# A change to a kernel

A Trainium2 kernel in raw Bass. Each change is traced through the code before it is run; then its result is given, and at the end why.

## The inputs

From the reference program:

~~~python
kernel_name = 'mk_rec_standalone_d1_rec_r8_047c03'
~~~

The reference program's inputs, by name, type and shape:

~~~text
r_dense: float32 [512, 13]
r_sparse: int32 [512, 26]
L0_rec_tables: float32 [26, 1250, 32]
L0_rec_lin_sparse_w: float32 [26, 1250]
L0_rec_lin_dense_w: float32 [13]
L0_rec_conv1_w: float32 [128, 676]
L0_rec_conv1_b: float32 [128]
L0_rec_conv2_w: float32 [128, 1664]
L0_rec_conv2_b: float32 [128]
L0_rec_cin_w: float32 [128, 1]
L0_rec_cin_b: float32 [1]
L0_rec_W1: float32 [845, 1024]
L0_rec_b1: float32 [1024]
L0_rec_W2: float32 [1024, 512]
L0_rec_b2: float32 [512]
L0_rec_W3: float32 [512, 256]
L0_rec_b3: float32 [256]
L0_rec_deep_w: float32 [256, 1]
L0_rec_deep_b: float32 [1]
L0_rec_bias: float32 [1]
~~~

## The kernel

This version passes the check below.

~~~python
from contextlib import ExitStack
import concourse.bass as bass
from concourse import mybir
F32 = mybir.dt.float32
F32R = mybir.dt.float32r
I32 = mybir.dt.int32
U32 = mybir.dt.uint32
ALU = mybir.AluOpType
ACT = mybir.ActivationFunctionType
AX = mybir.AxisListType
P = 128
B, M, V, E, ND = 512, 26, 1250, 32, 13
ROW = E + 1
HALF = 64
CH = 512
CB = CH // E
PB = 2 * CB
NPAIR = B // PB
GM = P // CB
NG = M // GM
ML = M - NG * GM
GJ = 1 + 2 * NG
NPR = M * (M + 1) // 2
UT = 3
UK = NPR // UT
T2 = M * HALF // P
XLO = 32
XK = XLO + M
D1, D2, D3 = 1024, 512, 256
K1, K2, K3 = 7, D1 // P, D2 // P
K1_LAST = ML * E + ND
WP = 1024
DENSE_AT = 96
RX = 3
SQR = 4
GSEM = 4
RING = 3
RP = 4
SUMS_IN = ({1: (1, 0), 2: (1, 1), 3: (1, 2)},
           {0: (1, 0), 1: (1, 1), 2: (1, 2), 5: (2, 0)},
           {0: (1, 1), 1: (1, 2), 5: (2, 0)})
L1_IN = ({4: 0, 5: 1}, {3: 0, 4: 1}, {2: 0, 3: 1})
X_LOW_AT, TURN_AT = (12, 9, 7), (11, 11, 9)
LOW_AT = (3, 5, 7)
WARM = 60
PIECE_AT = 8
C_B1, C_B2, C_B3, C_DEEP, C_CB1, C_CB2, C_CIN1, C_CIN2, C_AUX, C_END = 0, 8, 12, 14, 16, 17, 18, 20, 22, 23
SMALL_AT = 0
IND_AT = SMALL_AT + C_END
W1A_AT = IND_AT + 3 * PB
W1B_AT = W1A_AT + UT * P
FIX_AT = W1B_AT + UT * P
SEL1_AT = FIX_AT + UT * M
CONST = SEL1_AT + NPR
def build(nc, idx, table, dense_t, const, w2, mlp1, mlp2, mlp3, sel2, out):
    with ExitStack() as ctx:
        top = [nc.sbuf_base]
        def space(n):
            at = (top[0] + 63) // 64 * 64
            top[0] = at + n
            assert top[0] <= nc.sbuf_usable_end, top[0]
            return at
        def sb(name, shape, dt=F32, at=None):
            n = 4
            for k in shape[1:]:
                n *= k
            return nc.alloc_sbuf_tensor_at(name, shape, dt, offset=space(n) if at is None else at)
        def ps(name, shape, dt=F32):
            return ctx.enter_context(nc.psum_tensor(name, shape, dt))
        def sem(name):
            return ctx.enter_context(nc.semaphore(name))
        const_sb = sb("const_sb", [P, CONST])
        small_sb = const_sb[:, SMALL_AT:IND_AT]
        ind_sb = const_sb[:, IND_AT:W1A_AT].rearrange("p (k b) -> p k b", b=PB)
        w1a_sb = const_sb[0:UK, W1A_AT:W1B_AT].rearrange("p (u o) -> p u o", u=UT)
        w1b_sb = const_sb[0:UK, W1B_AT:FIX_AT].rearrange("p (u o) -> p u o", u=UT)
        fix_sb = const_sb[0:UK, FIX_AT:SEL1_AT].rearrange("p (u m) -> p u m", u=UT)
        sel1_f = const_sb[:, SEL1_AT:CONST].rearrange("p (u k) -> p u k", u=UT)
        aux = sb("aux", [P, B])
        lin = sb("lin", [P, NPAIR, 2])
        lin16 = sb("lin16", [NPAIR, PB])
        lin_row = sb("lin_row", [1, B])
        row_sb = sb("row_sb", [1, B])
        fold = sb("fold", [P, 2, NPAIR, CB])
        m1_hi = sb("m1_hi", [P, K1, D1], F32R)
        m1_lo = sb("m1_lo", [P, K1, D1], F32R)
        wpiece = [sb(f"wpiece{k}", [P, WP]) for k in range(2)]
        res1 = [sb(f"res1_{k}", [P, CH]) for k in range(2)]
        res2 = [sb(f"res2_{k}", [P, CH]) for k in range(2)]
        at_a = space((6 + 6 + SQR) * CH * 4)
        sq_hi = sb("sq_hi", [P, UT, 2, CH], F32R, at_a)
        sq_lo = sb("sq_lo", [P, UT, 2, CH], F32R, at_a + 6 * CH * 4)
        sq = sb("sq", [P, SQR, CH], F32, at_a + 12 * CH * 4)
        xt_hi = sb("xt_hi", [P, K1, B], F32R, at_a)
        xt_lo = sb("xt_lo", [P, K1, B], F32R, at_a + K1 * B * 4)
        at_c = space(0)
        xk = [sb(f"xk{k}", [P, 2, CH]) for k in range(2)]
        at_prod = space(0)
        prod = [sb(f"prod{k}", [P, 2, CH]) for k in range(RP)]
        raw = [sb(f"raw{k}", [P, CH]) for k in range(RX)]
        x = [sb(f"x{k}", [P, CH], F32R) for k in range(RX)]
        w1_hi = sb("w1_hi", [UK, UT, P], F32R)
        w1_lo = sb("w1_lo", [UK, UT, P], F32R)
        w2_sb = sb("w2_sb", [P, T2, HALF])
        sel1_sb = sb("sel1_sb", [P, UT, UK], F32R)
        sel2_sb = sb("sel2_sb", [P, T2, P], F32R)
        emb = sb("emb", [P, NPAIR, GJ, ROW])
        xt = sb("xt", [P, K1, B])
        idx_sb = sb("idx_sb", [P, 2, NPAIR, GJ], I32)
        wrap = sb("wrap", [P, NPAIR, GJ])
        inside = sb("inside", [P, NPAIR, GJ])
        clamped = sb("clamped", [P, NPAIR, GJ])
        rows = sb("rows", [P, NPAIR, GJ], U32)
        end_c = top[0]
        sel2_f = sb("sel2_f", [P, T2, P], F32, at_prod)
        top[0] = at_c
        m2_hi = sb("m2_hi", [P, K2, D2], F32R)
        m2_lo = sb("m2_lo", [P, K2, D2], F32R)
        m3_hi = sb("m3_hi", [P, K3, D3], F32R)
        m3_lo = sb("m3_lo", [P, K3, D3], F32R)
        h1_hi = sb("h1_hi", [P, K2, B], F32R)
        h1_lo = sb("h1_lo", [P, K2, B], F32R)
        hf = [sb(f"hf{k}", [P, B]) for k in range(2)]
        h3 = sb("h3", [P, 2, B])
        top[0] = max(top[0], end_c)
        h2_hi, h2_lo = xt_hi, xt_lo
        ring = [ps(f"ring{k}", [P, 2, CH]) for k in range(RING)]
        l1out = ps("l1out", [P, CH])
        l2out = ps("l2out", [P, CH])
        row_ps = l2out
        idx_in, const_in, w2_in = sem("idx_in"), sem("const_in"), sem("w2_in")
        sel_in, dense_in = sem("sel_in"), sem("dense_in")
        piece_in = [sem("piece_in0"), sem("piece_in1")]
        piece_hi, piece_lo = sem("piece_hi"), sem("piece_lo")
        idx_step, zeroed, raw_zero = sem("idx_step"), sem("zeroed"), sem("raw_zero")
        rows_in = [sem(f"rows_in{k}") for k in range(GSEM)]
        raw_in = [sem(f"raw_in{k}") for k in range(RX)]
        sel_done = sem("sel_done")
        w1_step, fix_done = sem("w1_step"), sem("fix_done")
        x_hi_done, x_lo_done = sem("x_hi_done"), sem("x_lo_done")
        sums_done, hi_done, lo_done = sem("sums_done"), sem("hi_done"), sem("lo_done")
        l1_done, l1_read, xk_ready = sem("l1_done"), sem("l1_read"), sem("xk_ready")
        spread_done, prod_done, main_done = sem("spread_done"), sem("prod_done"), sem("main_done")
        l2_read, fold1_done, fold2_done = sem("l2_read"), sem("fold1_done"), sem("fold2_done")
        turned, xt_hi_done, xt_lo_done = sem("turned"), sem("xt_hi_done"), sem("xt_lo_done")
        lin_step, lin_done, lin_copied, lin_in = sem("lin_step"), sem("lin_done"), sem("lin_copied"), sem("lin_in")
        mlp_done, tanh_done = sem("mlp_done"), sem("tanh_done")
        h_hi_done, h_lo_done = sem("h_hi_done"), sem("h_lo_done")
        row_done, row_read, out_done = sem("row_done"), sem("row_read"), sem("out_done")
        NTILE = NPAIR * T2
        PIECES = K1 + K2 // 2 + 1
        ROWS = 16 * GJ
        RAW = 16 * 2 * (NG + ML)
        MLP_BANKS = [l1out[:, :], ring[0][:, 0, :]]
        MT = [D1 // P, D2 // P, D3 // P]
        HT = sum(MT)
        def piece(k):
            if k < K1:
                n = P if k < K1 - 1 else K1_LAST
                return (wpiece[k % 2][0:n, :], mlp1[k * P:k * P + n, :], m1_hi[0:n, k, :], m1_lo[0:n, k, :])
            if k < PIECES - 1:
                j = 2 * (k - K1)
                return (wpiece[k % 2][:, :].rearrange("p (k n) -> p k n", k=2),
                        mlp2[j * P:(j + 2) * P, :].rearrange("(k p) n -> p k n", p=P),
                        m2_hi[:, j:j + 2, :], m2_lo[:, j:j + 2, :])
            return (wpiece[k % 2][:, :].rearrange("p (k n) -> p k n", k=K3),
                    mlp3.rearrange("(k p) n -> p k n", p=P), m3_hi[:, :, :], m3_lo[:, :, :])
        GROUPS = [(2 * g, 2 * g + 1) for g in range(T2 // 2)] + [(T2 - 1,)]
        slot_of, freed_by = {}, {}
        def sums_in(i, g):
            ahead, u = SUMS_IN[min(i, 2)].get(g, (0, 0))
            return (i + ahead, u) if ahead and i + ahead < NPAIR else None
        def enter(entry, order=[]):
            slot_of[entry] = len(order) % RING
            freed_by[entry] = order[-RING] if len(order) >= RING else None
            order.append(entry)
        for u in range(UT):
            enter(("sums", 0, u))
        for t in GROUPS[0]:
            enter(("spread", t))
        for i in range(NPAIR):
            for g in range(len(GROUPS)):
                ahead = [T2 * i + t for t in GROUPS[g + 1]] if g + 1 < len(GROUPS) else \
                    [T2 * (i + 1) + t for t in GROUPS[0]]
                for r in ahead:
                    if r < NTILE:
                        enter(("spread", r))
                if sums_in(i, g):
                    enter(("sums",) + sums_in(i, g))
        def l1_bank(i, c):
            return l2out if (i, c) == (0, 1) else l1out
        def sums_bank(i, u):
            return ring[slot_of["sums", i, u]]
        def spread_bank(r):
            return ring[slot_of["spread", r]]
        def lay_out_half(eng, i, c):
            s, at = i % RX, HALF * c
            for g in range(NG):
                eng.dma_start(raw[s][at + g * GM:at + (g + 1) * GM, :], emb[:, i, 1 + NG * c + g, 0:E])\
                   .then_inc(raw_in[s], 16)
            for q in range(ML):
                n = q * 2 * CB + c * CB
                eng.dma_start(raw[s][at + NG * GM + q:at + NG * GM + q + 1, :],
                              emb[n:n + CB, i, 0, 0:E]).then_inc(raw_in[s], 16)
        block = ctx.enter_context(nc.Block())
        @block.sync
        def _(sp):
            def load_piece(k):
                if k >= 2:
                    sp.wait_ge(piece_lo, k - 1)
                dst, src, _, _ = piece(k)
                sp.dma_start(dst, src).then_inc(piece_in[k % 2], 16)
            def lay_out(i):
                s = i % RX
                sp.wait_ge(rows_in[i % GSEM], ROWS * (i // GSEM + 1))
                if i < RX:
                    sp.wait_ge(raw_zero, i + 1)
                else:
                    sp.wait_ge(x_lo_done, 2 * (i - RX + 1))
                for c in range(2 if i else 1):
                    lay_out_half(sp, i, c)
            sp.dma_start(idx_sb[:, :, :, :], idx).then_inc(idx_in, 16)
            sp.dma_start(const_sb[:, :], const).then_inc(const_in, 16)
            sp.dma_start(sel2_f[:, :, :], sel2).then_inc(sel_in, 16)
            sp.dma_start(w2_sb[:, :, :], w2).then_inc(w2_in, 16)
            for i in range(RX):
                lay_out(i)
            sp.wait_ge(zeroed, 1)
            sp.dma_start(aux[DENSE_AT:DENSE_AT + ND, :], dense_t).then_inc(dense_in, 16)
            sp.dma_start(xt[ML * E:K1_LAST, K1 - 1, :], dense_t).then_inc(dense_in, 16)
            for i in range(NPAIR):
                if i + RX < NPAIR:
                    lay_out(i + RX)
                if 0 <= i - PIECE_AT + 2 < K1:
                    load_piece(i - PIECE_AT + 2)
            for k in range(K1, PIECES):
                load_piece(k)
            sp.wait_ge(lin_copied, 1)
            sp.dma_start(lin_row[:, :], lin16[:, :]).then_inc(lin_in, 16)
            sp.wait_ge(row_read, 1)
            sp.dma_start(out.rearrange("(a b) -> a b", a=1), row_sb[:, :]).then_inc(out_done, 16)
            sp.wait_ge(out_done, 16)
        @block.gpsimd
        def _(pool):
            def gather(i):
                if i:
                    pool.wait_ge(raw_in[(i - 1) % RX], RAW * ((i - 1) // RX + 1))
                if i >= GSEM:
                    pool.wait_ge(rows_in[i % GSEM], ROWS * (i // GSEM))
                for j in range(GJ):
                    n = ML * 2 * CB if j == 0 else P
                    pool.indirect_dma_start(
                        out=emb[0:n, i, j, :], out_offset=None, in_=table,
                        in_offset=bass.IndirectOffsetOnAxis(ap=rows[0:n, i, j:j + 1], axis=0),
                    ).then_inc(rows_in[i % GSEM], 16)
            def low(i, u):
                for c in range(2):
                    s = 2 * (UT * i + u) + c
                    pool.wait_ge(hi_done, s + 1)
                    if i == 2 and u == 0 and c == 0:
                        pool.wait_ge(lo_done, s)
                    nc.gpsimd.tensor_tensor(sq_lo[0:UK, u, c, :], sq[0:UK, s % SQR, :],
                                            sq_hi[0:UK, u, c, :].bitcast(F32), ALU.subtract).then_inc(lo_done, 1)
            def split_piece(k):
                src, _, hi, lo = piece(k)
                pool.wait_ge(piece_in[k % 2], 16 * (k // 2 + 1))
                nc.gpsimd.tensor_copy(hi, src).then_inc(piece_hi, 1)
                pool.wait_ge(piece_hi, k + 1)
                nc.gpsimd.tensor_tensor(lo, src, hi.bitcast(F32), ALU.subtract).then_inc(piece_lo, 1)
            for k in range(RX):
                nc.gpsimd.memset(raw[k][:, :], 0.0).then_inc(raw_zero, 1)
            pool.wait_ge(idx_step, 5)
            for i in range(RX):
                gather(i)
            for i in range(NPAIR):
                if 0 < i < NPAIR - 1:
                    for u in range(0 if i == 1 else 1, UT):
                        low(i + 1, u)
                if i + RX < NPAIR:
                    gather(i + RX)
                if 0 <= i - PIECE_AT < K1:
                    split_piece(i - PIECE_AT)
                if 0 < i < NPAIR - 2:
                    low(i + 2, 0)
            for k in range(K1):
                n = P if k < K1 - 1 else K1_LAST
                pool.wait_ge(xt_hi_done, k + 1)
                nc.gpsimd.tensor_tensor(xt_lo[0:n, k, :], xt[0:n, k, :], xt_hi[0:n, k, :].bitcast(F32),
                                        ALU.subtract).then_inc(xt_lo_done, 1)
            pool.wait_ge(main_done, NTILE)
            pool.wait_ge(lin_done, 1)
            for k in range(K1, PIECES):
                split_piece(k)
        @block.tensor
        def _(pe):
            def slot_free(*entry):
                last = freed_by[entry]
                if last is None:
                    return
                if last[0] == "spread":
                    pe.wait_ge(prod_done, last[1] + 1)
                else:
                    pe.wait_ge(hi_done, 2 * (UT * last[1] + last[2]) + 2)
            def sums_of(i, u):
                if u == 0:
                    pe.wait_ge(x_lo_done, 2 * (i + 1))
                slot_free("sums", i, u)
                for c in range(2):
                    at = HALF * c
                    mm = nc.tensor.matmul(sums_bank(i, u)[0:UK, c, :], sel1_sb[at:at + XK, u, :],
                                          x[i % RX][at:at + XK, :], start=True, stop=True)
                mm.then_inc(sums_done, 1)
            def layer1(i, c):
                if i:
                    pe.wait_ge(l1_read, 2 * i + c)
                for u in range(UT):
                    pe.wait_ge(lo_done, 2 * (UT * i + u) + c + 1)
                    for k, (w, s) in enumerate(((w1_hi, sq_hi), (w1_lo, sq_hi), (w1_hi, sq_lo))):
                        mm = nc.tensor.matmul(l1_bank(i, c)[:, :], w[:, u, :], s[0:UK, u, c, :],
                                              start=(u == 0 and k == 0), stop=(u == UT - 1 and k == 2))
                mm.then_inc(l1_done, 1)
            def spread_tile(r):
                i, t = r // T2, r % T2
                if t == 0:
                    pe.wait_ge(x_lo_done, 2 * (i + 1))
                slot_free("spread", r)
                for c in range(2):
                    at = HALF * c
                    mm = nc.tensor.matmul(spread_bank(r)[:, c, :], sel2_sb[at:at + XK, t, :],
                                          x[i % RX][at:at + XK, :], start=True, stop=True)
                mm.then_inc(spread_done, 1)
            def main(r):
                i, t = r // T2, r % T2
                if t == 0 and i == 0:
                    pe.wait_ge(l1_read, 2)
                elif t == 0:
                    pe.wait_ge(l2_read, i)
                pe.wait_ge(prod_done, r + 1)
                for c in range(2):
                    mm = nc.tensor.matmul(l2out[c * HALF:(c + 1) * HALF, :], w2_sb[:, t, :], prod[r % RP][:, c, :],
                                          start=(t == 0), stop=(t == T2 - 1))
                mm.then_inc(main_done, 1)
            pe.wait_ge(const_in, 16)
            pe.wait_ge(w1_step, 2)
            for u in range(UT):
                mm = nc.tensor.matmul(l1out[0:M, 0:P], fix_sb[:, u, :], w1a_sb[:, u, :],
                                      start=(u == 0), stop=(u == UT - 1))
            mm.then_inc(fix_done, 1)
            pe.wait_ge(sel_done, 1)
            for k in range(WARM):
                nc.tensor.matmul(l2out[0:UK, 0:2 * UK], sel1_sb[:, 0, :], sel1_sb[:, 0:2, :].rearrange("p u k -> p (u k)"),
                                 start=True, stop=True)
            for u in range(UT):
                sums_of(0, u)
            pe.wait_ge(sel_done, 2)
            spread_tile(0)
            spread_tile(1)
            pe.wait_ge(w1_step, 5)
            layer1(0, 0)
            layer1(0, 1)
            pe.wait_ge(w2_in, 16)
            for i in range(NPAIR):
                for g, tiles_now in enumerate(GROUPS):
                    if g + 1 < len(GROUPS):
                        for t in GROUPS[g + 1]:
                            spread_tile(T2 * i + t)
                    elif i + 1 < NPAIR:
                        for t in GROUPS[0]:
                            spread_tile(T2 * (i + 1) + t)
                    if sums_in(i, g):
                        sums_of(*sums_in(i, g))
                    for t in tiles_now:
                        main(T2 * i + t)
                    if g in L1_IN[min(i, 2)] and i + 1 < NPAIR:
                        layer1(i + 1, L1_IN[min(i, 2)][g])
            pe.wait_ge(lin_step, 1)
            for c in range(2):
                nc.tensor.matmul(ring[1][0:NPAIR, 1, 0:PB], lin[:, :, c], ind_sb[:, c, :], start=(c == 0), stop=False)
            nc.tensor.matmul(ring[1][0:NPAIR, 1, 0:PB], emb[0:ML * PB, :, 0, E], ind_sb[0:ML * PB, 2, :],
                             start=False, stop=True).then_inc(lin_done, 1)
            pe.wait_ge(xt_lo_done, K1)
            n = 0
            for layer, (hi, lo, kt, xh, xl) in enumerate((
                    (m1_hi, m1_lo, K1, xt_hi, xt_lo), (m2_hi, m2_lo, K2, h1_hi, h1_lo),
                    (m3_hi, m3_lo, K3, h2_hi, h2_lo))):
                before = sum(MT[:layer])
                pe.wait_ge(piece_lo, (K1, PIECES - 1, PIECES)[layer])
                for mt in range(MT[layer]):
                    if n >= 2:
                        pe.wait_ge(tanh_done, n - 1)
                    for k in range(kt):
                        if layer and mt == 0:
                            pe.wait_ge(h_lo_done, before - kt + k + 1)
                        r = K1_LAST if layer == 0 and k == K1 - 1 else P
                        for j, (w, h) in enumerate(((hi, xh), (lo, xh), (hi, xl))):
                            mm = nc.tensor.matmul(MLP_BANKS[n % 2], w[0:r, k, mt * P:(mt + 1) * P],
                                                  h[0:r, k, :], start=(k == 0 and j == 0),
                                                  stop=(k == kt - 1 and j == 2))
                    mm.then_inc(mlp_done, 1)
                    n += 1
                if layer == 0:
                    pe.wait_ge(fold1_done, NPAIR)
                    pe.wait_ge(fold2_done, NPAIR)
                    pe.wait_ge(dense_in, 32)
                    pe.wait_ge(l2_read, NPAIR)
                    nc.tensor.matmul(row_ps[0:1, :], small_sb[:, C_AUX:C_AUX + 1], aux[:, :], start=True, stop=False)
                    by_c = row_ps[0:1, :].rearrange("p (i c b) -> p c i b", c=2, b=CB)
                    for k, col in enumerate((C_CIN1, C_CIN2)):
                        for c in range(2):
                            nc.tensor.matmul(by_c[:, c], small_sb[:, col + c:col + c + 1],
                                             fold[:, k, :, :], start=False, stop=False, skip_group_check=True)
            for k in range(D3 // P):
                pe.wait_ge(tanh_done, HT - D3 // P + k + 1)
                mm = nc.tensor.matmul(row_ps[0:1, :], small_sb[:, C_DEEP + k:C_DEEP + k + 1], h3[:, k, :],
                                      start=False, stop=(k == D3 // P - 1))
            mm.then_inc(row_done, 1)
        @block.scalar
        def _(act):
            def x_high(i):
                act.wait_ge(raw_in[i % RX], RAW * (i // RX + 1))
                if i < RX:
                    act.wait_ge(zeroed, 2 + i)
                else:
                    act.wait_ge(spread_done, T2 * (i - RX + 1))
                nc.scalar.activation(x[i % RX][0:DENSE_AT, :], raw[i % RX][0:DENSE_AT, :], ACT.Copy)\
                  .then_inc(x_hi_done, 1)
            def squares(i, u):
                act.wait_ge(sums_done, UT * i + u + 1)
                if i and u == 0:
                    act.wait_ge(l1_done, 2 * i)
                for c in range(2):
                    s = 2 * (UT * i + u) + c
                    if s >= SQR:
                        act.wait_ge(lo_done, s - SQR + 1)
                    nc.scalar.activation(sq[0:UK, s % SQR, :], sums_bank(i, u)[0:UK, c, :], ACT.Square)
                    nc.scalar.activation(sq_hi[0:UK, u, c, :], sums_bank(i, u)[0:UK, c, :], ACT.Square).then_inc(hi_done, 1)
            def sigmoid(i, c):
                bank = l1_bank(i, c)
                act.wait_ge(l1_done, 2 * i + c + 1)
                if c == 0 and i >= 2:
                    act.wait_ge(prod_done, T2 * (i - 1))
                    act.wait_ge(fold1_done, i - 1)
                for q in range(2):
                    nc.scalar.activation(xk[i % 2][q * HALF:(q + 1) * HALF, c, :], bank[0:HALF, :], ACT.Sigmoid,
                                         bias=small_sb[0:HALF, C_CB1:C_CB1 + 1]).then_inc(xk_ready, 1)
                nc.scalar.activation(res1[i % 2][c * HALF:(c + 1) * HALF, :], bank[HALF:P, :], ACT.Sigmoid,
                                     bias=small_sb[HALF:P, C_CB1:C_CB1 + 1]).then_inc(l1_read, 1)
            def sigmoid2(i):
                act.wait_ge(main_done, T2 * (i + 1))
                if i >= 2:
                    act.wait_ge(fold2_done, i - 1)
                nc.scalar.activation(res2[i % 2][:, :], l2out[:, :], ACT.Sigmoid,
                                     bias=small_sb[:, C_CB2:C_CB2 + 1]).then_inc(l2_read, 1)
            act.wait_ge(zeroed, 1)
            nc.scalar.activation(row_sb[0:1, 0:1], aux[0:1, 0:1], ACT.Sigmoid)
            act.wait_ge(const_in, 16)
            nc.scalar.activation(sel1_sb[:, :, :], sel1_f[:, :, :], ACT.Copy).then_inc(sel_done, 1)
            act.wait_ge(sel_in, 16)
            nc.scalar.activation(sel2_sb[:, :, :], sel2_f[:, :, :], ACT.Copy).then_inc(sel_done, 1)
            act.wait_ge(rows_in[0], ROWS)
            act.wait_ge(raw_zero, 1)
            lay_out_half(act, 0, 1)
            x_high(0)
            act.wait_ge(w1_step, 5)
            for u in range(UT):
                squares(0, u)
            act.wait_ge(sel_done, 2)
            sigmoid(0, 0)
            sigmoid(0, 1)
            x_high(1)
            for u in range(UT):
                squares(1, u)
            sigmoid(1, 0)
            x_high(2)
            sigmoid(1, 1)
            for i in range(1, NPAIR):
                sigmoid2(i - 1)
                if i + 1 < NPAIR:
                    for u in range(0 if i == 1 else 1, UT):
                        squares(i + 1, u)
                if i + 2 < NPAIR:
                    x_high(i + 2)
                if i + 1 < NPAIR:
                    sigmoid(i + 1, 0)
                    sigmoid(i + 1, 1)
                if i + 2 < NPAIR:
                    squares(i + 2, 0)
            act.wait_ge(l1_done, 2 * NPAIR)
            act.wait_ge(lo_done, 2 * UT * NPAIR)
            act.wait_ge(turned, 2 * NPAIR)
            act.wait_ge(dense_in, 32)
            for k in range(K1):
                n = P if k < K1 - 1 else K1_LAST
                nc.scalar.activation(xt_hi[0:n, k, :], xt[0:n, k, :], ACT.Copy).then_inc(xt_hi_done, 1)
            sigmoid2(NPAIR - 1)
            act.wait_ge(lin_done, 1)
            nc.scalar.activation(lin16[:, :], ring[1][0:NPAIR, 1, 0:PB], ACT.Copy).then_inc(lin_copied, 1)
            n = 0
            for layer, bias in enumerate((C_B1, C_B2, C_B3)):
                for mt in range(MT[layer]):
                    act.wait_ge(mlp_done, n + 1)
                    if layer < 2 and n >= 2:
                        act.wait_ge(h_lo_done, n - 1)
                    dst = hf[n % 2][:, :] if layer < 2 else h3[:, mt, :]
                    nc.scalar.activation(dst, MLP_BANKS[n % 2], ACT.Tanh,
                                         bias=small_sb[:, bias + mt:bias + mt + 1]).then_inc(tanh_done, 1)
                    n += 1
        @block.vector
        def _(dve):
            def x_low(i):
                dve.wait_ge(x_hi_done, i + 1)
                for c in range(2):
                    at = HALF * c
                    nc.vector.tensor_tensor(x[i % RX][at + XLO:at + XK, :], raw[i % RX][at:at + M, :],
                                            x[i % RX][at:at + M, :].bitcast(F32), ALU.subtract).then_inc(x_lo_done, 1)
            def fold1_of(i):
                dve.wait_ge(l1_read, 2 * (i + 1))
                nc.vector.tensor_reduce(fold[:, 0, i, :], res1[i % 2][:, :].rearrange("p (b d) -> p b d", d=E),
                                        AX.X, ALU.add).then_inc(fold1_done, 1)
            def fold2_of(i):
                dve.wait_ge(l2_read, i + 1)
                nc.vector.tensor_reduce(fold[:, 1, i, :], res2[i % 2][:, :].rearrange("p (b d) -> p b d", d=E),
                                        AX.X, ALU.add).then_inc(fold2_done, 1)
            def low(i, u):
                for c in range(2):
                    s = 2 * (UT * i + u) + c
                    dve.wait_ge(hi_done, s + 1)
                    nc.vector.tensor_tensor(sq_lo[0:UK, u, c, :], sq[0:UK, s % SQR, :],
                                            sq_hi[0:UK, u, c, :].bitcast(F32), ALU.subtract).then_inc(lo_done, 1)
            def turn(i):
                dve.wait_ge(rows_in[i % GSEM], ROWS * (i // GSEM + 1))
                at = i * PB
                nc.vector.transpose(xt[:, 0:2 * NG, at:at + PB].rearrange("p k (c b) -> p c k b", c=2),
                                    emb[:, i, 1:GJ, 0:E].rearrange("p (c g) e -> p c g e", c=2)).then_inc(turned, 1)
                nc.vector.transpose(xt[0:ML * E, K1 - 1, at:at + PB], emb[0:ML * PB, i, 0, 0:E]).then_inc(turned, 1)
            dve.wait_ge(idx_in, 16)
            nc.vector.tensor_scalar(wrap[:, :, :], idx_sb[:, 0, :, :], 0.0, float(V), ALU.is_lt, ALU.mult)\
              .then_inc(idx_step, 1)
            dve.wait_ge(idx_step, 1)
            nc.vector.tensor_tensor(inside[:, :, :], idx_sb[:, 0, :, :], wrap[:, :, :], ALU.add).then_inc(idx_step, 1)
            dve.wait_ge(idx_step, 2)
            nc.vector.tensor_scalar(clamped[:, :, :], inside[:, :, :], 0.0, float(V - 1), ALU.max, ALU.min)\
              .then_inc(idx_step, 1)
            dve.wait_ge(idx_step, 3)
            nc.vector.tensor_tensor(rows[:, :, :], clamped[:, :, :], idx_sb[:, 1, :, :], ALU.add).then_inc(idx_step, 2)
            nc.vector.memset(aux[:, :], 1.0).then_inc(zeroed, 1)
            for k in range(RX):
                nc.vector.memset(x[k][:, :].bitcast(F32), 0.0).then_inc(zeroed, 1)
            dve.wait_ge(const_in, 16)
            nc.vector.tensor_tensor(w1b_sb[:, :, :], w1a_sb[:, :, :], w1b_sb[:, :, :], ALU.add).then_inc(w1_step, 1)
            dve.wait_ge(w1_step, 1)
            nc.vector.tensor_scalar(w1a_sb[:, :, :], w1b_sb[:, :, :], 0.5, None, ALU.mult).then_inc(w1_step, 1)
            dve.wait_ge(fix_done, 1)
            nc.vector.tensor_copy(w1a_sb[0:M, 0, :], l1out[0:M, 0:P]).then_inc(w1_step, 1)
            dve.wait_ge(w1_step, 3)
            nc.vector.tensor_copy(w1_hi[:, :, :], w1a_sb[:, :, :]).then_inc(w1_step, 1)
            dve.wait_ge(w1_step, 4)
            nc.vector.tensor_tensor(w1_lo[:, :, :], w1a_sb[:, :, :], w1_hi[:, :, :].bitcast(F32),
                                    ALU.subtract).then_inc(w1_step, 1)
            x_low(0)
            for u in range(UT):
                low(0, u)
            x_low(1)
            for i in range(NPAIR):
                for t in range(T2):
                    r = i * T2 + t
                    dve.wait_ge(spread_done, r + 1)
                    if t == 0:
                        dve.wait_ge(xk_ready, 4 * (i + 1))
                    if r >= RP:
                        dve.wait_ge(main_done, r - RP + 1)
                    nc.vector.tensor_tensor(prod[r % RP][:, :, :].rearrange("p c n -> p (c n)"),
                                            spread_bank(r)[:, :, :].rearrange("p c n -> p (c n)"),
                                            xk[i % 2][:, :, :].rearrange("p c n -> p (c n)"),
                                            ALU.mult).then_inc(prod_done, 1)
                    if t == 1 and i < 2:
                        fold1_of(i)
                    if i == 0 and t in LOW_AT:
                        low(1, LOW_AT.index(t))
                    if t == X_LOW_AT[min(i, 2)] and i + 2 < NPAIR:
                        x_low(i + 2)
                    if t == (0 if i == NPAIR - 1 else TURN_AT[min(i, 2)]):
                        turn(i)
                    if t == TURN_AT[min(i, 2)] and i:
                        fold2_of(i - 1)
                    if t == T2 - 1 and 0 < i < NPAIR - 1:
                        fold1_of(i + 1)
            nc.vector.tensor_reduce(lin[:, :, :], emb[:, :, 1:GJ, E].rearrange("p i (c g) -> p i c g", c=2),
                                    AX.X, ALU.add).then_inc(lin_step, 1)
            fold2_of(NPAIR - 1)
            dve.wait_ge(lin_step, 1)
            dve.wait_ge(lin_done, 1)
            n = 0
            for layer, (hi, lo) in enumerate(((h1_hi, h1_lo), (h2_hi, h2_lo))):
                for mt in range(MT[layer]):
                    dve.wait_ge(tanh_done, n + 1)
                    if layer and mt == 0:
                        dve.wait_ge(mlp_done, MT[0])
                    nc.vector.tensor_copy(hi[:, mt, :], hf[n % 2][:, :]).then_inc(h_hi_done, 1)
                    dve.wait_ge(h_hi_done, n + 1)
                    nc.vector.tensor_tensor(lo[:, mt, :], hf[n % 2][:, :], hi[:, mt, :].bitcast(F32),
                                            ALU.subtract).then_inc(h_lo_done, 1)
                    n += 1
            dve.wait_ge(row_done, 1)
            dve.wait_ge(lin_in, 16)
            nc.vector.tensor_tensor(row_sb[:, :], row_ps[0:1, :], lin_row[:, :], ALU.add).then_inc(row_read, 1)
def kernel(r_dense, r_sparse, L0_rec_tables, L0_rec_lin_sparse_w, L0_rec_lin_dense_w, L0_rec_conv1_w,
           L0_rec_conv1_b, L0_rec_conv2_w, L0_rec_conv2_b, L0_rec_cin_w, L0_rec_cin_b, L0_rec_W1, L0_rec_b1,
           L0_rec_W2, L0_rec_b2, L0_rec_W3, L0_rec_b3, L0_rec_deep_w, L0_rec_deep_b, L0_rec_bias):
    import numpy as np
    import concourse.bacc as bacc
    from concourse.bass_utils import run_bass_kernel_spmd
    a = np.asarray
    f32 = np.float32
    first = np.array([m for m in range(M)] + [m for m in range(M) for n in range(m + 1, M)])
    second = np.array([m for m in range(M)] + [n for m in range(M) for n in range(m + 1, M)])
    tiles = lambda w: np.ascontiguousarray(w.reshape(UT, UK, -1).transpose(1, 0, 2))
    conv1 = a(L0_rec_conv1_w).reshape(P, M, M)
    conv2 = a(L0_rec_conv2_w)[HALF:].reshape(HALF, HALF, T2, 2)
    pair_of = np.arange(NPR)
    sel1 = np.zeros((P, NPR), f32)
    sel2 = np.zeros((P, T2, 2, HALF), f32)
    for at in (0, XLO, HALF, HALF + XLO):
        sel1[at + first, pair_of] = 1
        sel1[at + second, pair_of] = 1
        for m in range(M):
            sel2[at + m, m // 2, m % 2, :] = 1
    fix = np.zeros((NPR, M), f32)
    fix[pair_of, first] = -1
    fix[pair_of, second] = -1
    fix[np.arange(M), np.arange(M)] = 1
    p = np.arange(P)
    feature = np.zeros((P, GJ), np.int32)
    batch = np.zeros((P, GJ), np.int32)
    feature[:ML * PB, 0] = NG * GM + p[:ML * PB] // PB
    batch[:ML * PB, 0] = p[:ML * PB] % PB
    for c in range(2):
        for g in range(NG):
            feature[:, 1 + NG * c + g] = g * GM + p // CB
            batch[:, 1 + NG * c + g] = c * CB + p % CB
    at = np.arange(NPAIR)[None, :, None] * PB + batch[:, None, :]
    idx = a(r_sparse)[at, np.broadcast_to(feature[:, None, :], at.shape)]
    ind = np.zeros((P, 3, PB), f32)
    for c in range(2):
        ind[p, c, c * CB + p % CB] = 1
    ind[p[:ML * PB], 2, p[:ML * PB] % PB] = 1
    small = np.zeros((P, C_END), f32)
    small[:, C_B1:C_B2] = a(L0_rec_b1).reshape(-1, P).T
    small[:, C_B2:C_B3] = a(L0_rec_b2).reshape(-1, P).T
    small[:, C_B3:C_DEEP] = a(L0_rec_b3).reshape(-1, P).T
    small[:, C_DEEP:C_CB1] = a(L0_rec_deep_w).reshape(-1, P).T
    small[:, C_CB1] = a(L0_rec_conv1_b)
    for j in range(2):
        small[j * HALF:(j + 1) * HALF, C_CB2] = a(L0_rec_conv2_b)[HALF:]
        small[j * HALF:(j + 1) * HALF, C_CIN1 + j] = a(L0_rec_cin_w)[:HALF, 0]
        small[j * HALF:(j + 1) * HALF, C_CIN2 + j] = a(L0_rec_cin_w)[HALF:, 0]
    small[0, C_AUX], small[1, C_AUX], small[2, C_AUX] = a(L0_rec_cin_b)[0], a(L0_rec_deep_b)[0], a(L0_rec_bias)[0]
    small[DENSE_AT:DENSE_AT + ND, C_AUX] = a(L0_rec_lin_dense_w)
    w1 = a(L0_rec_W1)
    mlp1 = np.zeros((K1, P, D1), f32)
    for k in range(2 * NG):
        for q in range(4):
            m = GM * (k // 2) + 2 * q + k % 2
            mlp1[k, q * E:(q + 1) * E] = w1[m * E:(m + 1) * E]
    mlp1[K1 - 1, :K1_LAST] = w1[NG * GM * E:]
    base = np.broadcast_to(feature[:, None, :] * V, idx.shape)
    rowwise = lambda w: tiles(w).reshape(UK, -1)
    const = np.zeros((P, CONST), f32)
    const[:, SMALL_AT:IND_AT] = small
    const[:, IND_AT:W1A_AT] = ind.reshape(P, -1)
    const[:UK, W1A_AT:W1B_AT] = rowwise(conv1[:, first, second].T)
    const[:UK, W1B_AT:FIX_AT] = rowwise(conv1[:, second, first].T)
    const[:UK, FIX_AT:SEL1_AT] = rowwise(fix)
    const[:, SEL1_AT:CONST] = sel1
    arrays = {
        "idx": np.ascontiguousarray(np.stack([idx, base], axis=1).astype(np.int32)),
        "table": np.concatenate([a(L0_rec_tables), a(L0_rec_lin_sparse_w)[:, :, None]], axis=2).reshape(M * V, ROW),
        "dense_t": np.ascontiguousarray(a(r_dense).T),
        "const": const,
        "w2": np.ascontiguousarray(conv2.transpose(3, 1, 2, 0).reshape(P, T2, HALF)),
        "mlp1": mlp1.reshape(K1 * P, D1), "mlp2": a(L0_rec_W2), "mlp3": a(L0_rec_W3),
        "sel2": np.ascontiguousarray(sel2.reshape(P, T2, P)),
    }
    nc = bacc.Bacc("TRN2", target_bir_lowering=False, num_devices=1)
    args = {k: nc.dram_tensor(f"in_{k}", v.shape, mybir.dt.from_np(v.dtype), kind="ExternalInput").ap()
            for k, v in arrays.items()}
    out = nc.dram_tensor("out_row", (B,), F32, kind="ExternalOutput").ap()
    build(nc, out=out, **args)
    r = run_bass_kernel_spmd(nc, [{f"in_{k}": v for k, v in arrays.items()}], core_ids=[0])
    return r.results[0]["out_row"]
~~~

## The check

Each version is built for the chip and then run in the instruction-level simulator with its race detector on. The run must end, and the outputs must be finite and agree with the reference within bounds. A version can fail by a data race, a semaphore race, a deadlock, NaN or inf, wrong values, a read of memory that it has not written, or a refusal by the build. The simulator fills memory that was never written with NaN and refuses most reads of bytes that still belong to an earlier tile.

## Change 1, to the kernel above

~~~diff
--- before.py
+++ after.py
@@ -35,13 +35,18 @@
 SQR = 4
 GSEM = 4
 RING = 3
-RP = 4
-SUMS_IN = ({1: (1, 0), 2: (1, 1), 3: (1, 2)},
-           {0: (1, 0), 1: (1, 1), 2: (1, 2), 5: (2, 0)},
-           {0: (1, 1), 1: (1, 2), 5: (2, 0)})
-L1_IN = ({4: 0, 5: 1}, {3: 0, 4: 1}, {2: 0, 3: 1})
-X_LOW_AT, TURN_AT = (12, 9, 7), (11, 11, 9)
-LOW_AT = (3, 5, 7)
+RP = 3
+COPIED = (2, 3, 6, 7, 10, 11)
+SPREAD = tuple(t for t in range(T2) if t not in COPIED)
+NC, NS = len(COPIED), len(SPREAD)
+RC = 4
+GROUPS = ((0, 1, 2, 3), (4, 5, 6, 7), (8, 9, 10, 11), (12,))
+SUMS_IN = ({1: ((1, 0), (1, 1)), 2: ((1, 2),)},
+           {0: ((1, 0), (1, 1)), 1: ((1, 2),), 3: ((2, 0), (2, 1))},
+           {0: ((1, 2),), 2: ((2, 0),), 3: ((2, 1),)})
+L1_IN = ({2: 0, 3: 1}, {1: 0, 2: 1}, {0: 0, 1: 1})
+X_LOW_AT, TURN_AT = (12, 7, 4), (11, 9, 8)
+LOW_AT = (5, 7, 9)
 WARM = 60
 PIECE_AT = 8
 C_B1, C_B2, C_B3, C_DEEP, C_CB1, C_CB2, C_CIN1, C_CIN2, C_AUX, C_END = 0, 8, 12, 14, 16, 17, 18, 20, 22, 23
@@ -76,6 +81,8 @@
         w1b_sb = const_sb[0:UK, W1B_AT:FIX_AT].rearrange("p (u o) -> p u o", u=UT)
         fix_sb = const_sb[0:UK, FIX_AT:SEL1_AT].rearrange("p (u m) -> p u m", u=UT)
         sel1_f = const_sb[:, SEL1_AT:CONST].rearrange("p (u k) -> p u k", u=UT)
+        assert (CONST - W1A_AT) * 4 >= 2 * CH * 4 + 60
+        at_last = (top[0] - (CONST - W1A_AT) * 4 + 63) // 64 * 64
         aux = sb("aux", [P, B])
         lin = sb("lin", [P, NPAIR, 2])
         lin16 = sb("lin16", [NPAIR, PB])
@@ -97,6 +104,7 @@
         xk = [sb(f"xk{k}", [P, 2, CH]) for k in range(2)]
         at_prod = space(0)
         prod = [sb(f"prod{k}", [P, 2, CH]) for k in range(RP)]
+        copied = [sb(f"copied{k}", [P, 2, CH]) for k in range(RC - 1)]
         raw = [sb(f"raw{k}", [P, CH]) for k in range(RX)]
         x = [sb(f"x{k}", [P, CH], F32R) for k in range(RX)]
         w1_hi = sb("w1_hi", [UK, UT, P], F32R)
@@ -111,6 +119,7 @@
         inside = sb("inside", [P, NPAIR, GJ])
         clamped = sb("clamped", [P, NPAIR, GJ])
         rows = sb("rows", [P, NPAIR, GJ], U32)
+        copied.append(sb(f"copied{RC - 1}", [P, 2, CH], F32, at_last))
         end_c = top[0]
         sel2_f = sb("sel2_f", [P, T2, P], F32, at_prod)
         top[0] = at_c
@@ -135,6 +144,7 @@
         idx_step, zeroed, raw_zero = sem("idx_step"), sem("zeroed"), sem("raw_zero")
         rows_in = [sem(f"rows_in{k}") for k in range(GSEM)]
         raw_in = [sem(f"raw_in{k}") for k in range(RX)]
+        copy_in = [sem(f"copy_in{k}") for k in range(RC)]
         sel_done = sem("sel_done")
         w1_step, fix_done = sem("w1_step"), sem("fix_done")
         x_hi_done, x_lo_done = sem("x_hi_done"), sem("x_lo_done")
@@ -165,28 +175,39 @@
                         m2_hi[:, j:j + 2, :], m2_lo[:, j:j + 2, :])
             return (wpiece[k % 2][:, :].rearrange("p (k n) -> p k n", k=K3),
                     mlp3.rearrange("(k p) n -> p k n", p=P), m3_hi[:, :, :], m3_lo[:, :, :])
-        GROUPS = [(2 * g, 2 * g + 1) for g in range(T2 // 2)] + [(T2 - 1,)]
         slot_of, freed_by = {}, {}
         def sums_in(i, g):
-            ahead, u = SUMS_IN[min(i, 2)].get(g, (0, 0))
-            return (i + ahead, u) if ahead and i + ahead < NPAIR else None
+            return [(i + ahead, u) for ahead, u in SUMS_IN[min(i, 2)].get(g, ()) if i + ahead < NPAIR]
+        def spreads_in(i, g):
+            if g + 1 < len(GROUPS):
+                return [T2 * i + t for t in GROUPS[g + 1] if t in SPREAD]
+            return [T2 * (i + 1) + t for t in GROUPS[0] if t in SPREAD and i + 1 < NPAIR]
+        def spreads_up_to(r):
+            return NS * (r // T2) + SPREAD.index(r % T2) + 1
+        def copies_up_to(r):
+            return NC * (r // T2) + COPIED.index(r % T2) + 1
+        def tile_of_copy(n):
+            return T2 * (n // NC) + COPIED[n % NC]
+        def tile_of_spread(n):
+            return T2 * (n // NS) + SPREAD[n % NS]
+        def prod_of(r):
+            if r % T2 in COPIED:
+                return copied[(copies_up_to(r) - 1) % RC]
+            return prod[(spreads_up_to(r) - 1) % RP]
         def enter(entry, order=[]):
             slot_of[entry] = len(order) % RING
             freed_by[entry] = order[-RING] if len(order) >= RING else None
             order.append(entry)
         for u in range(UT):
             enter(("sums", 0, u))
-        for t in GROUPS[0]:
-            enter(("spread", t))
+        for r in spreads_in(-1, len(GROUPS) - 1):
+            enter(("spread", r))
         for i in range(NPAIR):
             for g in range(len(GROUPS)):
-                ahead = [T2 * i + t for t in GROUPS[g + 1]] if g + 1 < len(GROUPS) else \
-                    [T2 * (i + 1) + t for t in GROUPS[0]]
-                for r in ahead:
-                    if r < NTILE:
-                        enter(("spread", r))
-                if sums_in(i, g):
-                    enter(("sums",) + sums_in(i, g))
+                for r in spreads_in(i, g):
+                    enter(("spread", r))
+                for j, u in sums_in(i, g):
+                    enter(("sums", j, u))
         def l1_bank(i, c):
             return l2out if (i, c) == (0, 1) else l1out
         def sums_bank(i, u):
@@ -217,20 +238,43 @@
                     sp.wait_ge(raw_zero, i + 1)
                 else:
                     sp.wait_ge(x_lo_done, 2 * (i - RX + 1))
+                    for n in range(NC * (i - RX + 1) - RC, NC * (i - RX + 1)):
+                        sp.wait_ge(copy_in[n % RC], 32 * (n // RC + 1))
                 for c in range(2 if i else 1):
                     lay_out_half(sp, i, c)
+            def copy(n):
+                r = tile_of_copy(n)
+                i, t = r // T2, r % T2
+                if n < RC:
+                    sp.wait_ge(raw_in[0], RAW)
+                else:
+                    sp.wait_ge(main_done, tile_of_copy(n - RC) + 1)
+                    sp.wait_ge(raw_in[i % RX], RAW * (i // RX + 1))
+                if n == RC - 1:
+                    sp.wait_ge(w1_step, 5)
+                    sp.wait_ge(sel_done, 1)
+                for c in range(2):
+                    at = HALF * c + 2 * t
+                    src = raw[i % RX][at:at + 2, :].unsqueeze(1).broadcast_to([2, HALF, CH])
+                    sp.dma_start(copied[n % RC][:, c, :], src).then_inc(copy_in[n % RC], 16)
             sp.dma_start(idx_sb[:, :, :, :], idx).then_inc(idx_in, 16)
             sp.dma_start(const_sb[:, :], const).then_inc(const_in, 16)
             sp.dma_start(sel2_f[:, :, :], sel2).then_inc(sel_in, 16)
             sp.dma_start(w2_sb[:, :, :], w2).then_inc(w2_in, 16)
-            for i in range(RX):
+            lay_out(0)
+            for n in range(RC):
+                copy(n)
+            for i in range(1, RX):
                 lay_out(i)
             sp.wait_ge(zeroed, 1)
             sp.dma_start(aux[DENSE_AT:DENSE_AT + ND, :], dense_t).then_inc(dense_in, 16)
             sp.dma_start(xt[ML * E:K1_LAST, K1 - 1, :], dense_t).then_inc(dense_in, 16)
             for i in range(NPAIR):
-                if i + RX < NPAIR:
-                    lay_out(i + RX)
+                for n in range(NC * i + RC, NC * i + RC + NC):
+                    if n < NC * NPAIR:
+                        copy(n)
+                    if n == NC * i + NC + 1 and i + RX < NPAIR:
+                        lay_out(i + RX)
                 if 0 <= i - PIECE_AT + 2 < K1:
                     load_piece(i - PIECE_AT + 2)
             for k in range(K1, PIECES):
@@ -263,8 +307,9 @@
                                             sq_hi[0:UK, u, c, :].bitcast(F32), ALU.subtract).then_inc(lo_done, 1)
             def split_piece(k):
                 src, _, hi, lo = piece(k)
-                pool.wait_ge(piece_in[k % 2], 16 * (k // 2 + 1))
-                nc.gpsimd.tensor_copy(hi, src).then_inc(piece_hi, 1)
+                if k >= K1:
+                    pool.wait_ge(piece_in[k % 2], 16 * (k // 2 + 1))
+                    nc.gpsimd.tensor_copy(hi, src).then_inc(piece_hi, 1)
                 pool.wait_ge(piece_hi, k + 1)
                 nc.gpsimd.tensor_tensor(lo, src, hi.bitcast(F32), ALU.subtract).then_inc(piece_lo, 1)
             for k in range(RX):
@@ -274,7 +319,7 @@
                 gather(i)
             for i in range(NPAIR):
                 if 0 < i < NPAIR - 1:
-                    for u in range(0 if i == 1 else 1, UT):
+                    for u in range(0 if i == 1 else 2, UT):
                         low(i + 1, u)
                 if i + RX < NPAIR:
                     gather(i + RX)
@@ -282,6 +327,7 @@
                     split_piece(i - PIECE_AT)
                 if 0 < i < NPAIR - 2:
                     low(i + 2, 0)
+                    low(i + 2, 1)
             for k in range(K1):
                 n = P if k < K1 - 1 else K1_LAST
                 pool.wait_ge(xt_hi_done, k + 1)
@@ -337,7 +383,7 @@
                     pe.wait_ge(l2_read, i)
                 pe.wait_ge(prod_done, r + 1)
                 for c in range(2):
-                    mm = nc.tensor.matmul(l2out[c * HALF:(c + 1) * HALF, :], w2_sb[:, t, :], prod[r % RP][:, c, :],
+                    mm = nc.tensor.matmul(l2out[c * HALF:(c + 1) * HALF, :], w2_sb[:, t, :], prod_of(r)[:, c, :],
                                           start=(t == 0), stop=(t == T2 - 1))
                 mm.then_inc(main_done, 1)
             pe.wait_ge(const_in, 16)
@@ -361,14 +407,10 @@
             pe.wait_ge(w2_in, 16)
             for i in range(NPAIR):
                 for g, tiles_now in enumerate(GROUPS):
-                    if g + 1 < len(GROUPS):
-                        for t in GROUPS[g + 1]:
-                            spread_tile(T2 * i + t)
-                    elif i + 1 < NPAIR:
-                        for t in GROUPS[0]:
-                            spread_tile(T2 * (i + 1) + t)
-                    if sums_in(i, g):
-                        sums_of(*sums_in(i, g))
+                    for r in spreads_in(i, g):
+                        spread_tile(r)
+                    for j, u in sums_in(i, g):
+                        sums_of(j, u)
                     for t in tiles_now:
                         main(T2 * i + t)
                     if g in L1_IN[min(i, 2)] and i + 1 < NPAIR:
@@ -421,7 +463,8 @@
                 if i < RX:
                     act.wait_ge(zeroed, 2 + i)
                 else:
-                    act.wait_ge(spread_done, T2 * (i - RX + 1))
+                    act.wait_ge(spread_done, NS * (i - RX + 1))
+                    act.wait_ge(sums_done, UT * (i - RX + 1))
                 nc.scalar.activation(x[i % RX][0:DENSE_AT, :], raw[i % RX][0:DENSE_AT, :], ACT.Copy)\
                   .then_inc(x_hi_done, 1)
             def squares(i, u):
@@ -451,6 +494,10 @@
                     act.wait_ge(fold2_done, i - 1)
                 nc.scalar.activation(res2[i % 2][:, :], l2out[:, :], ACT.Sigmoid,
                                      bias=small_sb[:, C_CB2:C_CB2 + 1]).then_inc(l2_read, 1)
+            def piece_high(k):
+                src, _, hi, _ = piece(k)
+                act.wait_ge(piece_in[k % 2], 16 * (k // 2 + 1))
+                nc.scalar.activation(hi, src, ACT.Copy).then_inc(piece_hi, 1)
             act.wait_ge(zeroed, 1)
             nc.scalar.activation(row_sb[0:1, 0:1], aux[0:1, 0:1], ACT.Sigmoid)
             act.wait_ge(const_in, 16)
@@ -476,7 +523,7 @@
             for i in range(1, NPAIR):
                 sigmoid2(i - 1)
                 if i + 1 < NPAIR:
-                    for u in range(0 if i == 1 else 1, UT):
+                    for u in range(0 if i == 1 else 2, UT):
                         squares(i + 1, u)
                 if i + 2 < NPAIR:
                     x_high(i + 2)
@@ -485,6 +532,9 @@
                     sigmoid(i + 1, 1)
                 if i + 2 < NPAIR:
                     squares(i + 2, 0)
+                    squares(i + 2, 1)
+                if 0 <= i - PIECE_AT < K1:
+                    piece_high(i - PIECE_AT)
             act.wait_ge(l1_done, 2 * NPAIR)
             act.wait_ge(lo_done, 2 * UT * NPAIR)
             act.wait_ge(turned, 2 * NPAIR)
@@ -564,13 +614,19 @@
             for i in range(NPAIR):
                 for t in range(T2):
                     r = i * T2 + t
-                    dve.wait_ge(spread_done, r + 1)
+                    n = copies_up_to(r) - 1 if t in COPIED else spreads_up_to(r) - 1
                     if t == 0:
                         dve.wait_ge(xk_ready, 4 * (i + 1))
-                    if r >= RP:
-                        dve.wait_ge(main_done, r - RP + 1)
-                    nc.vector.tensor_tensor(prod[r % RP][:, :, :].rearrange("p c n -> p (c n)"),
-                                            spread_bank(r)[:, :, :].rearrange("p c n -> p (c n)"),
+                    if t in COPIED:
+                        dve.wait_ge(copy_in[n % RC], 32 * (n // RC + 1))
+                        left = copied[n % RC]
+                    else:
+                        dve.wait_ge(spread_done, n + 1)
+                        if n >= RP:
+                            dve.wait_ge(main_done, tile_of_spread(n - RP) + 1)
+                        left = spread_bank(r)
+                    nc.vector.tensor_tensor(prod_of(r)[:, :, :].rearrange("p c n -> p (c n)"),
+                                            left[:, :, :].rearrange("p c n -> p (c n)"),
                                             xk[i % 2][:, :, :].rearrange("p c n -> p (c n)"),
                                             ALU.mult).then_inc(prod_done, 1)
                     if t == 1 and i < 2:
@@ -583,7 +639,7 @@
                         turn(i)
                     if t == TURN_AT[min(i, 2)] and i:
                         fold2_of(i - 1)
-                    if t == T2 - 1 and 0 < i < NPAIR - 1:
+                    if t == T2 - 2 and 0 < i < NPAIR - 1:
                         fold1_of(i + 1)
             nc.vector.tensor_reduce(lin[:, :, :], emb[:, :, 1:GJ, E].rearrange("p i (c g) -> p i c g", c=2),
                                     AX.X, ALU.add).then_inc(lin_step, 1)
~~~

### Trace

1. Hunks in the diff's order.
   - Constants: RP is 3, RC is 4, COPIED=(2,3,6,7,10,11), SPREAD=(0,1,4,5,8,9,12), so NC=6 and NS=7. There are new four-wide GROUPS, SUMS_IN, L1_IN, X_LOW_AT, TURN_AT and LOW_AT=(5,7,9).
   - SBUF: three `copied` slots after `prod`, and the fourth over the tail of const_sb at `at_last`.
   - Semaphores: copy_in[0..3].
   - Helpers: `sums_in` now returns a list, `spreads_in` and `prod_of` are new, and the loops that call the ring bookkeeping `enter` use `spreads_in` and `sums_in`.
   - SP: `copy(n)` DMAs from raw into `copied`, and `lay_out` waits on copy_in.
   - Pool/ACT: the high half of pieces 0..6 moves to ACT, and low and squares are regrouped.
   - PE: main reads `prod_of(r)`, and the group loop uses the helpers.
   - ACT: x_high waits spread_done NS*(...) and sums_done.
   - DVE: multiplies from `copied` in place or from the ring, and fold1_of moves to T2-2.

2. Does it fit? Offsets from sbuf_base:
   - const_sb is 1316*4=5264, padded to 5312. The small tensors reach 13760, m1_hi and m1_lo 71104, wpiece 79296, and res1 and res2 87488. Region A of 32768 gives at_c=120256.
   - xk 128448, prod 140736, copied 153024, raw 159168, x 165312, w1 168384, w2 171712, sel1 173116, sel2 (from 173120) 179776, emb 194560, xt 208896, idx 209792, then three of 448 and rows, 211584.
   - The Trainium skill's SBUF page gives about 208 KiB usable, 212992. About 1408 bytes remain for sbuf_base, whose value is not printed. The alternate layout ends at 202176. The sum fits unless the base is large.

3. Is `copied[3]` over const_sb safe? The tail from W1A_AT holds 1197*4=4788 bytes, and 4096+60 fits, so biases and ind stay intact. The tail's readers are the w1 steps, the fix matmul (fix_done precedes w1_step 3) and ACT's sel1 copy. copy(3) has `sp.wait_ge(w1_step, 5)` and `sp.wait_ge(sel_done, 1)`. Every reader is behind those two waits.

4. Does sel2_f, 6656 bytes at at_prod, touch `copied`? `copied[0]` starts 12288 bytes in, so no. prod[0] and prod[1] are first written after xk_ready 4, and ACT passes `act.wait_ge(sel_done, 2)` before those sigmoids.

5. Are the copied values right? Rows at 64c+2t and +1 of raw are each broadcast to 64 partitions, which is what sel2 selects with m//2 and m%2. The source's dim 0 is the partition and the repeat has step 0; the SBUF side obeys the dim 0 rule. The largest row is 64+23, within raw.

6. Is slot reuse of `copied` ordered? copy(n) for n>=4 waits main_done of tile_of_copy(n-4), so both the DVE write and the PE read are over. The count 32*(n//4+1) takes both DMAs, and the slot's next pair is issued only after DVE has consumed the former one. For lay_out(3), waits on copies 2..5 also cover 0 and 1, which share semaphores with 4 and 5. That holds.

7. Piece split: ACT raises piece_hi to 7, and Pool raises it from 8 on, after it has itself waited for 7. No mixed increment can meet a wait early.

8. Ring order, run by hand from `enter`: idx0..2 are sums(0,0), (0,1), (0,2). Then spread0 idx3, spread1 idx4. Pair 0, g=0 enters GROUPS[1] filtered: spread4 idx5, spread5 idx6; SUMS_IN[0] has no key 0. g=1 enters spread8 idx7, spread9 idx8, then sums(1,0) idx9 and sums(1,1) idx10.
   `freed_by` is order[-3]: sums(1,0) by spread5, sums(1,1) by spread8 (both slot 1). So slot_free makes PE wait prod_done>=6 for sums(1,0) and prod_done>=9 for sums(1,1).

9. PE in the first trips: spread4 needs hi_done 6. spread5 needs prod_done 1. main(0..3) needs prod_done 4, which copies 0 and 1 allow. In g=1, spread8 needs prod_done 2 and spread9 needs prod_done 5. sums(1,0) needs prod_done 6 and x_lo_done 4, both reached. Then PE stands at sums(1,1), waiting for prod_done 9, the product of tile 8.

10. DVE in pair 0: tiles 0..5 multiply; tile 5 (n=3) needs main_done 1, met. After t=5, `low(1, LOW_AT.index(t))` is low(1,0), needing hi_done 7 and 8. ACT gets sums_done 4 and runs squares(1,0), so it passes. Tiles 6 and 7 use copies 2 and 3, giving prod_done 8.
    After t=7 comes low(1,1): s=2*(3+1)=8, so `dve.wait_ge(hi_done, s + 1)` waits for 9.

11. Who can raise hi_done to 9? Only ACT's squares(1,1), behind `act.wait_ge(sums_done, UT * i + u + 1)`, which is 5. sums_done stands at 4; the fifth comes from PE's sums(1,1), which waits for prod_done 9. prod_done is incremented only by DVE's multiply, and the ninth is tile 8, after low(1,1) in DVE's program. The cycle is DVE to ACT to PE to DVE.

12. Could another path break it? Pool's low starts with pair 2, at i=1. sums_done, hi_done and prod_done have no other incrementer. The two sums follow both spreads 8 and 9 in the same group, and PE waits in program order. The older schedule placed sums(1,1) a group later, where it was freed by sums(1,0), so it had no such wait. The cycle stands on every schedule.

13. Remaining places: x_high(3) waits spread_done 7 and sums_done 3, which cover the readers of x[0]; raw[0] is guarded by lay_out's copy_in waits. m2 and m3 over `copied` and raw are written after main_done NTILE, which follows all copies. Nothing there fails earlier.

14. Weighing: the space margin depends on an unprinted base and is only a possibility. The cycle in pair 0 between low(1,1) after tile 7 and the ring slot of spread8 is certain. The forecast is a hang, with DVE at hi_done 9, ACT at sums_done 5 and PE at prod_done 9.

Verdict before the run: it deadlocks (chance of passing: 3 in 100).

### Result

The version deadlocked.

~~~text
DeadlockException: Deadlock detected!
simulate(): machine quiescent with 42 timeline(s) still parked — deadlock:
  core 0 I-1491: parked on SemWait { wait: SyncWait { sync_type: semaphore, id: 135, ant_name: Some("prod_done"), wait_mode: sem_ge_imm, wait_value: Some(9), wait_reg: None }, receive_overhead_ns: 29 }
  core 0 I-170: parked on SemWait { wait: SyncWait { sync_type: semaphore, id: 136, ant_name: Some("main_done"), wait_mode: sem_ge_imm, wait_value: Some(7), wait_reg: None }, receive_overhead_ns: 0 }
  core 0 I-3376: parked on SemWait { wait: SyncWait { sync_type: semaphore, id: 128, ant_name: Some("sums_done"), wait_mode: sem_ge_imm, wait_value: Some(5), wait_reg: None }, receive_overhead_ns: 4 }
[cut]
~~~

## Trying a fix

Steps 8 to 12 found this cycle. The printed `prod_done` 9 is PE at sums(1,1), `sums_done` 5 is ACT at squares(1,1), and `main_done` 7 is SP's copy(6), a follower. The list is cut; DVE is likely in it at `hi_done` 9. LOW_AT's 7 must follow tile 8.

~~~diff
--- before.py
+++ after.py
@@ -47,5 +47,5 @@
 L1_IN = ({2: 0, 3: 1}, {1: 0, 2: 1}, {0: 0, 1: 1})
 X_LOW_AT, TURN_AT = (12, 7, 4), (11, 9, 8)
-LOW_AT = (5, 7, 9)
+LOW_AT = (5, 8, 9)
 WARM = 60
 PIECE_AT = 8
~~~

Tile 8 now raises prod_done to 9 before low(1,1) waits, so sums(1,1) and its squares can run. The next wait also resolves: spread12 needs prod_done 10, which tile 9 supplies before low(1,2). The slots of pairs 1 to 3, the copies, the piece split and the folds show no further cycle when traced. No space or count changes. The remaining risk is a race or wrong value in the parts that the first run never reached. Chance of passing: 87 in 100.

The patched version passed the check.

The patched version passes, which confirms the cycle and shows that none remains in the simulator; it was not run on a chip. The patch cures the fault: prod_done 9 now precedes the wait in `low(1, 1)`. It adds no semaphore wait and gives up only that call's place, one tile earlier. DVE's wait at `hi_done` 9 is read from the code, not from the printed message. No second place needs mending.

## Why change 1 failed

A bank's freeing wait must not depend on an instruction that its supplier runs only after waiting for that bank's own next result. The rule follows from `order[-RING]` and from each engine's program order.

In the earlier kernel sums(1,1) came after spreads 6 and 7, which wait for prod_done 5 and 6. Its own bank was freed by sums(1,0), at hi_done 8. DVE ran low(1,1) after tile 5, with those products made. A chip would hang too, since the cycle consists of the program's own semaphore waits.

The trace in hindsight. The forecast was right. Steps 8 to 11 decided it, and they hold. The message shows PE and ACT where step 14 put them; DVE's wait is not in its printed part.
Step 2 left the fit open on an unprinted base. The result settles it: the program was built and run. The patched version changes only `LOW_AT`, so the code that steps 3 to 7 and 13 examined passed the check with it, though no run tested those hunks alone.

To carry over. When a change regroups work that shares a ring of banks, list the new ring order, take each entry's freeing wait, and check that the engine which must satisfy it has no earlier instruction that waits, directly or through another engine, on that entry's own result or on anything that the waiting engine issues after it.
